# PSUM handed out bank by bank from one eight-bank tile, value heads packed 17 columns apart, and the attention and expert stages moved to other slots

A Trainium2 kernel in Tile, reviewed for correctness before it was run.

## The reference

~~~python
import numpy as np
import jax
import jax.numpy as jnp
def _softmax(x, axis=-1):
    return jax.nn.softmax(x, axis=axis)
def _gelu(x):
    return jax.nn.gelu(x, approximate=True)
def _silu(x):
    return jax.nn.silu(x)
def _sigmoid(x):
    return jax.nn.sigmoid(x)
def _layernorm(x, axis=-1, eps=1e-05):
    m = jnp.mean(x, axis=axis, keepdims=True)
    v = jnp.var(x, axis=axis, keepdims=True)
    return (x - m) / jnp.sqrt(v + eps)
def _scatter_add(tgt, idx, src, axis=0):
    return tgt.at[idx].add(src)
def _segment_sum(src, seg, n):
    return jax.ops.segment_sum(src, seg, n)
kernel_name = 'mk_seq_postln_d1_jaxref_r4_981e43'
def setup_inputs(seed: int=0):
    np.random.seed(seed)
    _w = jnp.asarray
    def _L0_attn_setup():
        import jax, jax.numpy as jnp
        import numpy as np
        import math
        N_HEAD = 16
        def _causal_attn(q, k, v):
            d_k = q.shape[-1]
            s = jnp.einsum('bhqd,bhkd->bhqk', q, k) / math.sqrt(d_k)
            L, S = (q.shape[-2], k.shape[-2])
            mask = jnp.tril(jnp.ones((L, S), dtype=bool))
            s = jnp.where(mask, s, -jnp.inf)
            a = jax.nn.softmax(s, axis=-1)
            return jnp.einsum('bhqk,bhkd->bhqd', a, v)
        key = jax.random.key(seed)
        ks = jax.random.split(key, 8)
        B, T, C = (2, 512, 256)
        scale = 0.02
        return {'x': jax.random.normal(ks[0], (B, T, C), dtype=jnp.float32), 'W_attn': jax.random.normal(ks[1], (C, 2 * C), dtype=jnp.float32) * scale, 'b_attn': jnp.zeros((2 * C,), dtype=jnp.float32), 'W_k2': jax.random.normal(ks[2], (C, C), dtype=jnp.float32) * scale, 'b_k2': jnp.zeros((C,), dtype=jnp.float32), 'W_proj': jax.random.normal(ks[3], (C, C), dtype=jnp.float32) * scale, 'b_proj': jnp.zeros((C,), dtype=jnp.float32)}
    _L0_attn_in = _L0_attn_setup()
    def _L0_ffn_setup():
        import jax, jax.numpy as jnp
        import numpy as np
        NUM_EXPERTS = 8
        HIDDEN = 256
        INTER = 256
        BATCH = 2
        SEQ = 256
        TOP_K = 2
        SWIGLU_ALPHA = 1.702
        LIMIT = 7.0
        def _grouped_mm(x, w, expert_ids):
            onehot = jax.nn.one_hot(expert_ids, w.shape[0], dtype=x.dtype)
            y_all = jnp.einsum('tk,ekn->etn', x, w)
            return jnp.einsum('te,etn->tn', onehot, y_all)
        def _gpt_oss_swiglu(x):
            gate = jnp.minimum(x[..., ::2], LIMIT)
            up = jnp.clip(x[..., 1::2], -LIMIT, LIMIT)
            glu = gate * jax.nn.sigmoid(gate * SWIGLU_ALPHA)
            return (up + 1.0) * glu
        key = jax.random.key(seed)
        ks = jax.random.split(key, 7)
        hidden_states = jax.random.normal(ks[0], (BATCH, SEQ, HIDDEN), jnp.float32)
        router_indices = jax.random.randint(ks[1], (BATCH * SEQ, TOP_K), 0, NUM_EXPERTS)
        routing_weights = jax.nn.softmax(jax.random.normal(ks[2], (BATCH * SEQ, NUM_EXPERTS), jnp.float32), axis=-1)
        scale = 0.02
        gate_up_proj = jax.random.normal(ks[3], (NUM_EXPERTS, HIDDEN, 2 * INTER), jnp.float32) * scale
        gate_up_proj_bias = jax.random.normal(ks[4], (NUM_EXPERTS, 2 * INTER), jnp.float32) * scale
        down_proj = jax.random.normal(ks[5], (NUM_EXPERTS, INTER, HIDDEN), jnp.float32) * scale
        down_proj_bias = jax.random.normal(ks[6], (NUM_EXPERTS, HIDDEN), jnp.float32) * scale
        return {'hidden_states': hidden_states, 'router_indices': router_indices, 'routing_weights': routing_weights, 'gate_up_proj': gate_up_proj, 'gate_up_proj_bias': gate_up_proj_bias, 'down_proj': down_proj, 'down_proj_bias': down_proj_bias}
    _L0_ffn_in = _L0_ffn_setup()
    _d = {'L0_attn_x': _L0_attn_in['x'], 'L0_attn_W_attn': _L0_attn_in['W_attn'], 'L0_attn_b_attn': _L0_attn_in['b_attn'], 'L0_attn_W_k2': _L0_attn_in['W_k2'], 'L0_attn_b_k2': _L0_attn_in['b_k2'], 'L0_attn_W_proj': _L0_attn_in['W_proj'], 'L0_attn_b_proj': _L0_attn_in['b_proj'], 'L0_ffn_router_indices': _L0_ffn_in['router_indices'], 'L0_ffn_routing_weights': _L0_ffn_in['routing_weights'], 'L0_ffn_gate_up_proj': _L0_ffn_in['gate_up_proj'], 'L0_ffn_gate_up_proj_bias': _L0_ffn_in['gate_up_proj_bias'], 'L0_ffn_down_proj': _L0_ffn_in['down_proj'], 'L0_ffn_down_proj_bias': _L0_ffn_in['down_proj_bias']}
    _x0 = _d['L0_attn_x']
    _d['L0_attn_x'] = jax.random.normal(jax.random.fold_in(jax.random.key(seed), 1), (32, 512, 256), dtype=_x0.dtype)
    del _x0
    return _d
def reference(L0_attn_x, L0_attn_W_attn, L0_attn_b_attn, L0_attn_W_k2, L0_attn_b_k2, L0_attn_W_proj, L0_attn_b_proj, L0_ffn_router_indices, L0_ffn_routing_weights, L0_ffn_gate_up_proj, L0_ffn_gate_up_proj_bias, L0_ffn_down_proj, L0_ffn_down_proj_bias):
    def _L0_attn_ref(x, W_attn, b_attn, W_k2, b_k2, W_proj, b_proj):
        import jax, jax.numpy as jnp
        import numpy as np
        import math
        N_HEAD = 16
        def _causal_attn(q, k, v):
            d_k = q.shape[-1]
            s = jnp.einsum('bhqd,bhkd->bhqk', q, k) / math.sqrt(d_k)
            L, S = (q.shape[-2], k.shape[-2])
            mask = jnp.tril(jnp.ones((L, S), dtype=bool))
            s = jnp.where(mask, s, -jnp.inf)
            a = jax.nn.softmax(s, axis=-1)
            return jnp.einsum('bhqk,bhkd->bhqd', a, v)
        B, T, C = x.shape
        H = N_HEAD
        d = C // H
        qk = x @ W_attn + b_attn
        q, k = (qk[..., :C], qk[..., C:])
        q = q.reshape(B, T, H, d).transpose(0, 2, 1, 3)
        k = k.reshape(B, T, H, d).transpose(0, 2, 1, 3)
        v = x.reshape(B, T, H, d).transpose(0, 2, 1, 3)
        y = _causal_attn(q, k, v)
        e = v[:, :, 1:, :] - y[:, :, :-1, :]
        k2 = (x[:, :-1] @ W_k2 + b_k2).reshape(B, T - 1, H, d).transpose(0, 2, 1, 3)
        q2 = q[:, :, 1:, :]
        y2 = _causal_attn(q2, k2, e)
        y2 = jnp.concatenate([jnp.zeros_like(y2[:, :, :1, :]), y2], axis=2)
        def proj(t):
            return t.transpose(0, 2, 1, 3).reshape(B, T, C) @ W_proj + b_proj
        return proj(y) + proj(y2)
    def _L0_ffn_ref(hidden_states, router_indices, routing_weights, gate_up_proj, gate_up_proj_bias, down_proj, down_proj_bias):
        import jax, jax.numpy as jnp
        import numpy as np
        NUM_EXPERTS = 8
        HIDDEN = 256
        INTER = 256
        BATCH = 2
        SEQ = 256
        TOP_K = 2
        SWIGLU_ALPHA = 1.702
        LIMIT = 7.0
        def _grouped_mm(x, w, expert_ids):
            onehot = jax.nn.one_hot(expert_ids, w.shape[0], dtype=x.dtype)
            y_all = jnp.einsum('tk,ekn->etn', x, w)
            return jnp.einsum('te,etn->tn', onehot, y_all)
        def _gpt_oss_swiglu(x):
            gate = jnp.minimum(x[..., ::2], LIMIT)
            up = jnp.clip(x[..., 1::2], -LIMIT, LIMIT)
            glu = gate * jax.nn.sigmoid(gate * SWIGLU_ALPHA)
            return (up + 1.0) * glu
        B = hidden_states.shape[0]
        H = hidden_states.shape[-1]
        x = hidden_states.reshape(-1, H)
        M = x.shape[0]
        top_k = router_indices.shape[1]
        num_experts = gate_up_proj.shape[0]
        topk_weights = jnp.take_along_axis(routing_weights, router_indices, axis=1)
        flat_experts = router_indices.reshape(-1)
        sort_idx = jnp.argsort(flat_experts)
        sorted_pos = sort_idx // top_k
        expert_sorted = flat_experts[sort_idx]
        grouped = x[sorted_pos]
        gate_up = _grouped_mm(grouped, gate_up_proj, expert_sorted)
        gate_up = gate_up + gate_up_proj_bias[expert_sorted]
        inter = _gpt_oss_swiglu(gate_up)
        down = _grouped_mm(inter, down_proj, expert_sorted)
        down = down + down_proj_bias[expert_sorted]
        down = down * topk_weights.reshape(-1)[sort_idx][:, None]
        out = jnp.zeros((M, H), x.dtype).at[sorted_pos].add(down)
        return out.reshape(B, -1, H)
    x = L0_attn_x
    x = _layernorm(x + _L0_attn_ref(x, L0_attn_W_attn, L0_attn_b_attn, L0_attn_W_k2, L0_attn_b_k2, L0_attn_W_proj, L0_attn_b_proj), axis=-1)
    x = _layernorm(x + _L0_ffn_ref(x, L0_ffn_router_indices, L0_ffn_routing_weights, L0_ffn_gate_up_proj, L0_ffn_gate_up_proj_bias, L0_ffn_down_proj, L0_ffn_down_proj_bias), axis=-1)
    return x
_drawn_inputs = setup_inputs
def setup_inputs(seed=0):
    import zlib
    import numpy as np
    out = dict(_drawn_inputs(seed))
    spreads = {'L0_attn_b_attn': (0.0, 0.8), 'L0_attn_b_k2': (0.0, 2.0), 'L0_attn_b_proj': (0.0, 0.1)}
    factors = {'L0_attn_W_attn': 8.0,
     'L0_attn_W_k2': 8.0,
     'L0_ffn_routing_weights': 8.0,
     'L0_ffn_gate_up_proj': 8.0,
     'L0_ffn_gate_up_proj_bias': 29.498,
     'L0_ffn_down_proj': 8.0,
     'L0_ffn_down_proj_bias': 200.0}
    for name, (base, spread) in spreads.items():
        noise = np.random.default_rng([zlib.crc32(name.encode()), seed]).standard_normal(out[name].shape)
        drawn = base * np.exp(spread * noise) if base else spread * noise
        out[name] = jnp.asarray(drawn.astype(out[name].dtype))
    for name, factor in factors.items():
        out[name] = (out[name] * factor).astype(out[name].dtype)
    return out
~~~

## The kernel before

This version passed the check below.

~~~python
from contextlib import ExitStack
from functools import partial
import concourse.bass as bass
import concourse.tile as tile
from concourse import mybir
from concourse.masks import make_identity
from concourse._compat import with_exitstack
F32 = mybir.dt.float32
BF16 = mybir.dt.bfloat16
I32 = mybir.dt.int32
AF = mybir.ActivationFunctionType
ALU = mybir.AluOpType
AX = mybir.AxisListType
P = 128
HD = 16
HS = 32
GH = 4
NH2 = 2
EPS = 1e-5
NEG = -3.0e38
ALPHA = 1.702
LIMIT = 7.0
@with_exitstack
def block_kernel(
    ctx: ExitStack,
    tc: tile.TileContext,
    x: bass.AP,
    xT: bass.AP,
    w_qkk2: bass.AP,
    b_qkk2: bass.AP,
    w_proj: bass.AP,
    b_proj: bass.AP,
    idx: bass.AP,
    rw: bass.AP,
    w_gu: bass.AP,
    b_gu: bass.AP,
    w_dn: bass.AP,
    b_dn: bass.AP,
    out: bass.AP,
):
    nc = tc.nc
    B, T, C = x.shape
    NB = T // P
    NC = C // P
    NG = C // (GH * HD)
    E = w_gu.shape[0]
    NF = w_gu.shape[3] // P
    M = idx.shape[0]
    assert M == T, "the experts' tokens are those of the first sequence"
    ctx.enter_context(tc.manual_schedule(engines={mybir.EngineType.PE}))
    const = ctx.enter_context(tc.tile_pool(name="const", bufs=1))
    seq = ctx.enter_context(tc.tile_pool(name="seq", bufs=2))
    grp = ctx.enter_context(tc.tile_pool(name="grp", bufs=3))
    work = ctx.enter_context(tc.tile_pool(name="work", bufs=2))
    small = ctx.enter_context(tc.tile_pool(name="small", bufs=4))
    psum = ctx.enter_context(tc.tile_pool(name="psum", bufs=4, space=bass.MemoryType.PSUM))
    def bank2(name):
        return psum.tile([P, 2, T], F32, tag="ps", name=name)
    wq_sb = const.tile([P, 3, NC, C], F32, name="wq_sb")
    for m in range(3):
        for c in range(NC):
            nc.sync.dma_start(
                wq_sb[:, m, c].rearrange("p (h d) -> p h d", d=HD),
                w_qkk2[m, c * P : (c + 1) * P].rearrange("p (h s) -> p h s", s=HS)[:, :, 0:HD],
            )
    bq_sb = const.tile([P, 3, NG], F32, name="bq_sb")
    nc.sync.dma_start(bq_sb, b_qkk2)
    bp_qk = const.tile([P, 3, NG // 2], F32, name="bp_qk")
    for h in range(2 * GH):
        nc.sync.dma_start(
            bp_qk[HD * h : HD * (h + 1)],
            b_qkk2[HS * (h % GH) : HS * (h % GH) + HD, :, h // GH :: 2],
        )
    q_t = [const.tile([P, T], F32, name=f"q_t{i}") for i in range(5)]
    kk_t = [const.tile([P, 2, T], F32, name=f"kk_t{i}") for i in range(6)]
    wp_sb = const.tile([P, NC, C], F32, name="wp_sb")
    nc.scalar.dma_start(wp_sb, w_proj.rearrange("(c p) f -> p c f", p=P))
    bp_sb = const.tile([P, C], F32, name="bp_sb")
    nc.scalar.dma_start(bp_sb, b_proj.broadcast_to([P, C]))
    bp2 = const.tile([P, C], F32, name="bp2")
    nc.vector.tensor_add(bp2, bp_sb, bp_sb)
    ident = const.tile([P, P], F32, name="ident")
    make_identity(nc, ident)
    mhalf = const.tile([P, NB], F32, name="mhalf")
    nc.gpsimd.memset(mhalf, -0.5)
    pick = const.tile([P, NB, P], BF16, name="pick")
    hide = const.tile([P, NB, 4, P], BF16, name="hide")
    nc.gpsimd.memset(pick, 0.0)
    nc.gpsimd.memset(hide, 0.0)
    for r in range(GH):
        rows = slice(HS * r, HS * (r + 1))
        for c in range(NB):
            nc.gpsimd.affine_select(
                pick[rows, c], pick[rows, c], pattern=[[-1, P]], compare_op=ALU.not_equal, fill=1.0,
                base=HS * c, channel_multiplier=1,
            )
            for k in range(4):
                nc.gpsimd.affine_select(
                    hide[rows, c, k], hide[rows, c, k], pattern=[[-1, P]], compare_op=ALU.is_ge, fill=NEG,
                    base=HS * c - k // 2, channel_multiplier=1,
                )
        nc.gpsimd.memset(hide[HS * r : HS * r + 1, 0, 3, 0:1], 0.0)
    v_pad = const.tile([P, NB, NG * GH, HS], F32, name="v_pad")
    e_pad = const.tile([P, NB, NG * GH, HS], F32, name="e_pad")
    for t in (v_pad, e_pad):
        nc.gpsimd.memset(t, 1.0)
    mx = [const.tile([P, NB, GH, HS], F32, name=f"mx{i}") for i in range(2)]
    for t in mx:
        nc.vector.memset(t, 0.0)
    zero = mx[0].rearrange("p n h s -> p (n h s)")
    for t in q_t:
        nc.scalar.activation(t, zero, AF.Identity, bias=bq_sb[:, 0, 0:1])
    for t in kk_t:
        for m in range(2):
            nc.scalar.activation(t[:, m], zero, AF.Identity, bias=bq_sb[:, 1 + m, 0:1])
    seqs = {}
    groups = {}
    def load(b):
        s = seqs[b] = {}
        s["xT"] = seq.tile([P, NC, T], F32, tag="xT", name=f"xT{b}")
        nc.sync.dma_start(s["xT"], xT[b].rearrange("(c p) t -> p c t", p=P))
        s["x"] = seq.tile([P, NB, C], F32, tag="x", name=f"x{b}")
        nc.sync.dma_start(s["x"], x[b].rearrange("(n p) c -> p n c", p=P))
    def load_next(b):
        s = seqs[b]
        s["xs"] = seq.tile([P, NB, C], F32, tag="xs", name=f"xs{b}")
        nc.sync.dma_start(s["xs"][:, 0 : NB - 1], x[b, 1 : T - P + 1].rearrange("(n p) c -> p n c", p=P))
        nc.sync.dma_start(s["xs"][0 : P - 1, NB - 1], x[b, T - P + 1 : T])
        nc.sync.dma_start(s["xs"][P - 1 : P, NB - 1], x[b, T - 1 : T])
    def prepare(n):
        b, g = divmod(n, NG)
        s = seqs[b]
        heads = slice(g * GH, (g + 1) * GH)
        nc.gpsimd.tensor_copy(
            v_pad[:, :, heads, 0:HD], s["x"].rearrange("p n (h d) -> p n h d", d=HD)[:, :, heads]
        )
    def project(two, m):
        b, half = divmod(two, NG // 2)
        ps = bank2(f"pj{two}_{m}")
        for c in range(NC):
            nc.tensor.matmul(
                ps[:, 0], wq_sb[:, m, c, half * P : (half + 1) * P], seqs[b]["xT"][:, c], start=(c == 0), stop=(c == NC - 1)
            )
        pk = work.tile([P, T], F32, tag=f"half{(two * 3 + m) % 2}", name=f"pk{two}_{m}", bufs=1)
        nc.scalar.activation(pk, ps[:, 0], AF.Identity, bias=bp_qk[:, m, half : half + 1])
        for k in range(2):
            n = 2 * two + k
            d = groups.setdefault(n, {})
            if m == 0:
                t = d["q"] = q_t[n % len(q_t)]
            else:
                d["kk"] = kk_t[n % len(kk_t)]
                t = d["kk"][:, m - 1]
            for h in range(GH):
                r = (GH * k + h) * HD
                nc.sync.dma_start(t[HS * h : HS * h + HD], pk[r : r + HD])
    units = [
        ([(3, 0, 1, 0)], 3, 1, (0, 1)),
        ([(2, 0, 1, 0), (0, 0, 1, 3)], 2, 1, (0, 2)),
        ([(1, 0, 2, 0)], 1, 2, (1, 3)),
        ([(3, 1, 1, 0)], 3, 1, (2, 3)),
        ([(2, 1, 1, 0), (0, 1, 1, 3)], 2, 1, (2, 4)),
    ]
    def maxima(n, u, pair):
        d = groups[n]
        parts, first, step, kinds = units[u]
        ps = bank2(f"sm{n}_{u}_{pair}")
        blocks = ps.rearrange("p h (k c) -> p h k c", c=P)
        work = []
        def mask(c, hh, rows):
            nc.tensor.matmul(
                blocks[:, hh, first::step, HS * c :],
                pick[rows, c],
                hide[rows, c, kinds[0] : kinds[1], HS * c :],
                start=(c == 0),
                stop=False,
            )
        for c in (0, *range(NB - 1, 0, -1)):
            work.append(((kinds[1] - kinds[0]) * (P - HS * c), partial(mask, c)))
        views = []
        def score(view, i, a, na, keys, stop, hh, rows):
            nc.tensor.matmul(
                view[:, hh, :, keys],
                d["q"][rows, i * P : (i + 1) * P],
                d["kk"][rows, a : a + na, keys],
                start=False,
                stop=stop,
            )
        for i, a, na, at in parts:
            nk = (i + 1) * P
            view = ps[:, :, at * P : at * P + na * nk].rearrange("p h (a k) -> p h a k", k=nk)
            views.append((view, mx[n % 2][:, i, NH2 * pair : NH2 * (pair + 1), HD + a : HD + a + na]))
            order = [slice(i * P, nk), slice(0, i * P)] if i else [slice(0, P)]
            for keys in order:
                stop = at == parts[-1][3] and keys == order[-1]
                work.append((4 * na * (keys.stop - keys.start), partial(score, view, i, a, na, keys, stop)))
        def largest():
            for view, to in views:
                nc.vector.tensor_reduce(to, view, AX.X, ALU.max)
        return work, largest
    def augment(n):
        d = groups[n]
        ps = bank2(f"mt{n}")
        for i in range(NB):
            nc.tensor.transpose(
                ps[:, 0, i * P : (i + 1) * P], mx[n % 2][:, i].rearrange("p h s -> p (h s)"), ident
            )
        d["qm"] = grp.tile([P, T], F32, tag="qm", name=f"qm{n}")
        nc.scalar.copy(d["qm"], ps[:, 0])
        nc.gpsimd.tensor_add(d["qm"], d["qm"], d["q"])
    banks = [
        [(0, 2, 0), (1, 2, 2)],
        [(1, 0, 0)],
        [(1, 1, 0), (1, 3, 3)],
        [(0, 0, 0)],
        [(0, 1, 0), (0, 3, 3)],
    ]
    def scores(n, u, pair):
        parts = [p for p in banks[u] if 0 <= n - p[0] < n_all]
        if not parts:
            return [], lambda: None
        ps = bank2(f"sc{n}_{u}_{pair}")
        pt = work.tile([P, NH2, T], F32, tag=f"pt{u}", name=f"pt{n}_{u}_{pair}")
        todo = []
        def score(d, a, j, at, hh, rows):
            nc.tensor.matmul(
                ps[:, hh, at * P : at * P + T - j * P],
                d["kk"][rows, a, j * P : (j + 1) * P],
                d["qm"][rows, j * P :],
                start=True,
                stop=True,
            )
        for a, j, at in parts:
            groups[n - a]["pt", a, j, pair] = pt[:, :, at * P : at * P + T - j * P]
            todo.append((4 * (T - j * P), partial(score, groups[n - a], a, j, at)))
        def exponentials():
            lo = parts[0][2] * P
            hi = parts[-1][2] * P + T - parts[-1][1] * P
            nc.scalar.activation(pt[:, :, lo:hi], ps[:, :, lo:hi], AF.Exp, scale=HD**-0.5)
            for a, j, at in parts:
                diag = pt[:, :, at * P : (at + 1) * P]
                nc.gpsimd.affine_select(
                    diag, diag, pattern=[[0, NH2], [1, P]], compare_op=ALU.is_ge, fill=0.0, base=-a,
                    channel_multiplier=-1,
                )
        return todo, exponentials
    def slot(n, u):
        streams = []
        for pair in range(2):
            sc = partial(scores, n - 2, u, pair)
            mm = partial(maxima, n, u, pair) if 0 <= n < n_all else lambda: ([], lambda: None)
            streams.append([mm, sc] if pair == 0 else [sc, mm])
        todo = []
        second = [(1, 0), (0, 0), (0, 1), (1, 1)]
        started, done = [-1, -1], [0, 0]
        for pair, k in second:
            products, after = streams[pair][k]()
            for m, (cost, emit) in enumerate(products):
                last = m == len(products) - 1
                todo.append((started[pair], len(todo), pair, emit, after if last else None))
                started[pair], done[pair] = done[pair], done[pair] + cost
        for _, _, pair, emit, after in sorted(todo, key=lambda t: t[:2]):
            for hh in range(NH2):
                h = NH2 * pair + hh
                emit(hh, slice(HS * h, HS * (h + 1)))
            if after:
                after()
    def values(n, a):
        b, g = divmod(n, NG)
        d = groups[n]
        vals = (v_pad, e_pad)[a]
        ps = bank2(f"av{n}_{a}")
        order = [0, 2, 1, 3] if a == 0 else [0, 1, 3, 2]
        for j in order:
            for h in range(GH):
                nc.tensor.matmul(
                    ps[HS * h : HS * (h + 1), 0, j * P :],
                    vals[:, j, g * GH + h, :],
                    d["pt", a, j, h // NH2][:, h % NH2],
                    start=(j == order[0]),
                    stop=(j == order[-1]),
                )
        avs = d["avs", a] = work.tile([P, T], F32, tag="avs", name=f"avs{n}_{a}")
        nc.scalar.copy(avs, ps[:, 0])
    def normalize(n, a):
        b, g = divmod(n, NG)
        d, s = groups[n], seqs[b]
        ps = bank2(f"yt{n}_{a}")
        for i in range(NB):
            nc.tensor.transpose(ps[:, 0, i * P : (i + 1) * P], d["avs", a][:, i * P : (i + 1) * P], ident)
        got = ps[:, 0].rearrange("p (n h s) -> p n h s", h=GH, s=HS)
        rden = small.tile([P, NB, GH], F32, tag="rden", name=f"rden{n}_{a}")
        sums = got[:, :, :, HD]
        if a:
            den = small.tile([P, NB, GH], F32, tag="den", name=f"den{n}")
            nc.vector.tensor_scalar_max(den, sums, 1e-30)
            sums = den
        nc.vector.reciprocal(rden, sums)
        rb = rden.unsqueeze(3).to_broadcast([P, NB, GH, HD])
        cols = slice(g * GH * HD, (g + 1) * GH * HD)
        def heads(t):
            return t[:, :, cols].rearrange("p n (h d) -> p n h d", d=HD)
        if a == 0:
            if g == 0:
                s["y"] = seq.tile([P, NB, C], F32, tag="y", name=f"y{b}")
            nc.vector.tensor_mul(heads(s["y"]), got[:, :, :, 0:HD], rb)
            nc.gpsimd.tensor_sub(e_pad[:, :, g * GH : (g + 1) * GH, 0:HD], heads(s["xs"]), heads(s["y"]))
        else:
            y2 = work.tile([P, NB, GH * HD], F32, tag="y2", name=f"y2_{n}")
            nc.vector.tensor_mul(y2.rearrange("p n (h d) -> p n h d", d=HD), got[:, :, :, 0:HD], rb)
            nc.gpsimd.tensor_add(s["y"][:, :, cols], s["y"][:, :, cols], y2)
            groups.pop(n)
    def norm(t, name):
        mv = small.tile([P, NB, 2], F32, tag="mv", name=f"mv{name}")
        for i in range(NB):
            stats = small.tile([P, nc.vector.BN_STATS_DIM], F32, tag="stats", name=f"st{name}_{i}")
            nc.vector.bn_stats(stats, t[:, i])
            nc.vector.bn_aggr(mv[:, i], stats)
        rstd = small.tile([P, NB], F32, tag="rstd", name=f"rs{name}")
        nc.gpsimd.tensor_scalar_add(rstd, mv[:, :, 1], EPS)
        nc.gpsimd.tensor_tensor(rstd, rstd, mhalf, ALU.pow)
        for i in range(NB):
            nc.vector.tensor_scalar(t[:, i], t[:, i], mv[:, i, 0:1], rstd[:, i : i + 1], ALU.subtract, ALU.mult)
    def second_norm(b, t):
        norm(t, f"b{b}")
        nc.sync.dma_start(out[b].rearrange("(n p) c -> p n c", p=P), t)
    def turn(b):
        s = seqs[b]
        s["xr"] = seq.tile([P, NB, C], F32, tag="xr", name=f"xr{b}", bufs=1)
        nc.sync.dma_start(s["xr"], x[b].rearrange("(n p) c -> p n c", p=P))
        nc.gpsimd.tensor_add(s["xr"], s["xr"], bp2.unsqueeze(1).to_broadcast([P, NB, C]))
        ysT = s["ysT"] = work.tile([P, NC, T], F32, tag="ysT", name=f"ysT{b}", bufs=1)
        ps = bank2(f"ys{b}")
        for c in range(NC):
            for i in range(NB):
                nc.tensor.transpose(ps[:, c, i * P : (i + 1) * P], s["y"][:, i, c * P : (c + 1) * P], ident)
        nc.scalar.copy(ysT, ps)
    def attended(b, half):
        s = seqs[b]
        if half == 0:
            pool = seq if b else const
            s["h"] = pool.tile([P, NB, C], F32, tag="h" if b else "h0", name=f"h{b}")
        ps = bank2(f"po{b}_{half}")
        two = slice(2 * half, 2 * half + 2)
        for i in range(2):
            for c in range(NC):
                nc.tensor.matmul(
                    ps[:, 0, i * C : (i + 1) * C],
                    s["ysT"][:, c, (2 * half + i) * P : (2 * half + i + 1) * P],
                    wp_sb[:, c],
                    start=(c == 0),
                    stop=(c == NC - 1),
                )
        nc.vector.tensor_add(
            s["h"][:, two], ps[:, 0].rearrange("p (i c) -> p i c", c=C), s["xr"][:, two]
        )
        if b:
            twice_normed(b, half)
        elif half:
            norm(s["h"], f"a{b}")
    def twice_normed(b, half):
        t = seqs[b]["h"]
        mv = small.tile([P, 2, 2], F32, tag="mv2", name=f"mv{b}_{half}")
        for k in range(2):
            stats = small.tile([P, nc.vector.BN_STATS_DIM], F32, tag="stats", name=f"st{b}_{half}_{k}")
            nc.vector.bn_stats(stats, t[:, 2 * half + k])
            nc.vector.bn_aggr(mv[:, k], stats)
        r = small.tile([P, 2], F32, tag="r2", name=f"r{b}_{half}")
        nc.gpsimd.tensor_scalar(r, mv[:, :, 1], 1.0 + EPS, EPS * EPS, ALU.mult, ALU.add)
        nc.gpsimd.tensor_tensor(r, r, mhalf[:, 0:2], ALU.pow)
        for k in range(2):
            i = 2 * half + k
            nc.gpsimd.tensor_scalar(t[:, i], t[:, i], mv[:, k, 0:1], r[:, k : k + 1], ALU.subtract, ALU.mult)
    def store(b):
        nc.sync.dma_start(out[b].rearrange("(n p) c -> p n c", p=P), seqs.pop(b)["h"])
    moe = {}
    def route():
        ids = const.tile([P, NB, 2], I32, name="ids")
        nc.gpsimd.dma_start(ids, idx.rearrange("(n p) k -> p n k", p=P))
        idf = const.tile([P, NB, 2], F32, name="idf")
        nc.vector.tensor_copy(idf, ids)
        rws = const.tile([P, NB, E], F32, name="rws")
        nc.gpsimd.dma_start(rws, rw.rearrange("(n p) e -> p n e", p=P))
        num = const.tile([P, E], I32, name="num")
        nc.gpsimd.iota(num, pattern=[[1, E]], base=0, channel_multiplier=0)
        numf = const.tile([P, E], F32, name="numf")
        nc.vector.tensor_copy(numf, num)
        wt = moe["w"] = const.tile([P, NB, E], F32, name="wt")
        hit = const.tile([P, NB, E], F32, name="hit")
        for i in range(NB):
            nc.vector.tensor_scalar(hit[:, i], numf, idf[:, i, 0:1], None, ALU.is_equal)
            nc.vector.scalar_tensor_tensor(wt[:, i], numf, idf[:, i, 1:2], hit[:, i], ALU.is_equal, ALU.add)
        nc.vector.tensor_mul(wt, wt, rws)
        moe["b_gu"] = const.tile([P, E, 2, NF], F32, name="b_gu_sb")
        nc.gpsimd.dma_start(moe["b_gu"], b_gu)
        moe["ones"] = const.tile([1, P], F32, name="ones")
        nc.vector.memset(moe["ones"], 1.0)
        moe["acc"] = const.tile([P, NB, C], F32, name="acc")
    def turn_tokens():
        moe["xT"] = const.tile([P, NC, T], F32, name="x1T")
        ps = bank2("x1T_ps")
        for c in range(NC):
            for i in range(NB):
                nc.tensor.transpose(ps[:, c, i * P : (i + 1) * P], seqs[0]["h"][:, i, c * P : (c + 1) * P], ident)
        nc.vector.tensor_copy(moe["xT"], ps)
    def load_expert(e):
        gu = moe["gu", e] = seq.tile([P, NC, 2, NF * P], F32, tag="gu", name=f"gu{e}")
        nc.sync.dma_start(gu, w_gu[e].rearrange("(c p) k f -> p c k f", p=P))
        dn = moe["dn", e] = seq.tile([P, NF, C], F32, tag="dn", name=f"dn{e}", bufs=1)
        nc.sync.dma_start(dn, w_dn[e].rearrange("(f p) c -> p f c", p=P))
        bd = moe["b_dn", e] = seq.tile([1, C], F32, tag="bd", name=f"bd{e}")
        nc.sync.dma_start(bd, b_dn[:, e])
    def hidden(e, f):
        if f == 0:
            moe["h", e] = work.tile([P, NF, T], F32, tag="hid", name=f"hid{e}", bufs=1)
        ps = bank2(f"gu{e}_{f}")
        half = []
        for k in range(2):
            for c in range(NC):
                nc.tensor.matmul(
                    ps[:, k],
                    moe["gu", e][:, c, k, f * P : (f + 1) * P],
                    moe["xT"][:, c],
                    start=(c == 0),
                    stop=(c == NC - 1),
                )
        for k in range(2):
            t = work.tile([P, T], F32, tag=f"half{k}", name=f"hf{e}_{f}_{k}", bufs=1)
            nc.vector.tensor_scalar(t, ps[:, k], moe["b_gu"][:, e, k, f : f + 1], LIMIT, ALU.add, ALU.min)
            half.append(t)
        gate, up = half
        sig = work.tile([P, T], F32, tag="sig", name=f"sig{e}_{f}", bufs=1)
        nc.scalar.activation(sig, gate, AF.Sigmoid, scale=ALPHA)
        nc.gpsimd.tensor_mul(sig, sig, gate)
        nc.vector.tensor_scalar(up, up, -LIMIT, 1.0, ALU.max, ALU.add)
        nc.gpsimd.tensor_mul(moe["h", e][:, f], sig, up)
    def down(e):
        ps = bank2(f"dn{e}").rearrange("p b (i c) -> p (b i) c", c=C)
        for i in range(NB):
            nc.tensor.matmul(ps[:, i], moe["ones"], moe["b_dn", e], start=True, stop=False)
            for f in range(NF):
                nc.tensor.matmul(
                    ps[:, i], moe["h", e][:, f, i * P : (i + 1) * P], moe["dn", e][:, f], start=False, stop=(f == NF - 1)
                )
        for i in range(NB):
            nc.vector.scalar_tensor_tensor(
                moe["acc"][:, i],
                ps[:, i],
                moe["w"][:, i, e : e + 1],
                (moe["acc"] if e else seqs[0]["h"])[:, i],
                ALU.mult,
                ALU.add,
            )
    n_all = B * NG
    first_expert = 2 * NG + 2
    def step(n):
        ready = lambda k: 0 <= k < n_all
        rest = [[] for _ in units]
        b, r = divmod(n, NG)
        if r == 1 and b + 1 < B:
            load(b + 1)
        if r == 3 and b + 1 < B:
            load_next(b + 1)
        if ready(n):
            prepare(n)
        if ready(n - 1):
            rest[3].append(lambda: augment(n - 1))
        if ready(n - 3):
            rest[1].append(lambda: normalize(n - 3, 0))
            rest[3].append(lambda: values(n - 3, 1))
            rest[4].append(lambda: normalize(n - 3, 1))
        two = n // 2 + 1
        if ready(2 * two):
            for m, s in [(0, 1)] if n % 2 == 0 else [(1, 1), (2, 2)]:
                rest[s].append(lambda m=m: project(two, m))
        if ready(n - 2):
            rest[4].append(lambda: values(n - 2, 0))
        b, r = divmod(n - 4, NG)
        if r == NG - 1 and 0 <= b < B:
            rest[2].append(lambda: turn(b))
        b2, r2 = divmod(n - 5, NG)
        if r2 == NG - 1 and 0 <= b2 < B:
            rest[0].append(lambda: attended(b2, 0))
            rest[2].append(lambda: attended(b2, 1))
        b3, r3 = divmod(n - 6, NG)
        if r3 == NG - 1 and 1 <= b3 < B:
            rest[1].append(lambda: store(b3))
        e = n - first_expert
        if e == -1:
            rest[4] += [route, turn_tokens, lambda: load_expert(0)]
        if 0 <= e < E:
            if e + 1 < E:
                load_expert(e + 1)
            rest[0].append(lambda: hidden(e, 0))
            rest[2].append(lambda: hidden(e, 1))
            rest[4].append(lambda: down(e))
        if e == E:
            rest[4].append(lambda: second_norm(0, moe["acc"]))
        for s in range(len(units)):
            slot(n, s)
            for f in rest[s]:
                f()
    load(0)
    load_next(0)
    for m in range(3):
        project(0, m)
    for n in range(max(n_all + 6, first_expert + E + 1)):
        step(n)
def kernel(
    L0_attn_x,
    L0_attn_W_attn,
    L0_attn_b_attn,
    L0_attn_W_k2,
    L0_attn_b_k2,
    L0_attn_W_proj,
    L0_attn_b_proj,
    L0_ffn_router_indices,
    L0_ffn_routing_weights,
    L0_ffn_gate_up_proj,
    L0_ffn_gate_up_proj_bias,
    L0_ffn_down_proj,
    L0_ffn_down_proj_bias,
):
    import numpy as np
    import concourse.bacc as bacc
    from concourse.bass_utils import run_bass_kernel_spmd
    x = np.asarray(L0_attn_x)
    B, T, C = x.shape
    NH = C // HD
    def heads_apart(w):
        w = w.reshape(*w.shape[:-1], NH, HD)
        pad = np.zeros((*w.shape[:-1], HS - HD), w.dtype)
        w = np.concatenate([w, pad], axis=-1)
        return w.reshape(*w.shape[:-2], NH * HS)
    w_attn, w_k2 = np.asarray(L0_attn_W_attn), np.asarray(L0_attn_W_k2)
    b_attn, b_k2 = np.asarray(L0_attn_b_attn), np.asarray(L0_attn_b_k2)
    w_qkk2 = np.stack([heads_apart(w) for w in (w_attn[:, :C], w_attn[:, C:], w_k2)])
    b_qkk2 = np.stack([heads_apart(v) for v in (b_attn[:C], b_attn[C:], b_k2)])
    by_head = b_qkk2.reshape(3, NH, HS)
    by_head[1, :, HD] = -1.0
    by_head[2, :, HD + 1] = -1.0
    b_qkk2 = b_qkk2.reshape(3, -1, P).transpose(2, 0, 1)
    gu, gub = np.asarray(L0_ffn_gate_up_proj), np.asarray(L0_ffn_gate_up_proj_bias)
    E, I = gu.shape[0], gu.shape[2] // 2
    w_gu = gu.reshape(E, C, I, 2).transpose(0, 1, 3, 2)
    b_gu = gub.reshape(E, I // P, P, 2).transpose(2, 0, 3, 1)
    arrays = {
        "x": x,
        "xT": x.transpose(0, 2, 1),
        "w_qkk2": w_qkk2,
        "b_qkk2": b_qkk2,
        "w_proj": L0_attn_W_proj,
        "b_proj": np.asarray(L0_attn_b_proj).reshape(1, C),
        "idx": L0_ffn_router_indices,
        "rw": L0_ffn_routing_weights,
        "w_gu": w_gu,
        "b_gu": b_gu,
        "w_dn": L0_ffn_down_proj,
        "b_dn": np.asarray(L0_ffn_down_proj_bias).reshape(1, E, C),
    }
    arrays = {f"in_{k}": np.ascontiguousarray(v) for k, v in arrays.items()}
    nc = bacc.Bacc("TRN2", target_bir_lowering=False, num_devices=1)
    args = [
        nc.dram_tensor(k, a.shape, mybir.dt.from_np(a.dtype), kind="ExternalInput").ap() for k, a in arrays.items()
    ]
    out = nc.dram_tensor("out_0", (B, T, C), F32, kind="ExternalOutput").ap()
    with tile.TileContext(nc) as tc:
        block_kernel(tc, *args, out)
    r = run_bass_kernel_spmd(nc, [arrays], core_ids=[0])
    return r.results[0]["out_0"]
~~~

## The change

The change replaces four two-bank PSUM slots with one tile covering all eight banks and a ring counter, so that work needing one bank no longer holds two. Value and error heads are stored 17 columns apart, and each 32-column stationary read runs on into the next head, whose surplus output rows nobody reads. The saved SBUF pays for two more probability buffers, so value products, normalization, projections and output stages can move to later or better balanced slots. Expert weights become single-buffered and are reloaded right after their last use.

~~~diff
--- before.py
+++ after.py
@@ -17,8 +17,9 @@
 GH = 4
 NH2 = 2
 EPS = 1e-5
 NEG = -3.0e38
+HV = HD + 1
 ALPHA = 1.702
 LIMIT = 7.0
 @with_exitstack
 def block_kernel(
@@ -52,11 +53,21 @@
     seq = ctx.enter_context(tc.tile_pool(name="seq", bufs=2))
     grp = ctx.enter_context(tc.tile_pool(name="grp", bufs=3))
     work = ctx.enter_context(tc.tile_pool(name="work", bufs=2))
     small = ctx.enter_context(tc.tile_pool(name="small", bufs=4))
-    psum = ctx.enter_context(tc.tile_pool(name="psum", bufs=4, space=bass.MemoryType.PSUM))
-    def bank2(name):
-        return psum.tile([P, 2, T], F32, tag="ps", name=name)
+    psum = ctx.enter_context(tc.tile_pool(name="psum", bufs=1, space=bass.MemoryType.PSUM))
+    banks_of = psum.tile([P, 8, T], F32, name="banks")
+    taken = [0]
+    def take(n):
+        got = [(taken[0] + k) % 8 for k in range(n)]
+        taken[0] += n
+        return got
+    def bank():
+        return banks_of[:, take(1)[0]]
+    def together(got, apart=False):
+        if not apart and got[1] == got[0] + 1:
+            return [(slice(0, NH2), banks_of[:, got[0] : got[1] + 1])]
+        return [(slice(k, k + 1), banks_of[:, b : b + 1]) for k, b in enumerate(got)]
     wq_sb = const.tile([P, 3, NC, C], F32, name="wq_sb")
     for m in range(3):
         for c in range(NC):
             nc.sync.dma_start(
@@ -74,12 +85,11 @@
     q_t = [const.tile([P, T], F32, name=f"q_t{i}") for i in range(5)]
     kk_t = [const.tile([P, 2, T], F32, name=f"kk_t{i}") for i in range(6)]
     wp_sb = const.tile([P, NC, C], F32, name="wp_sb")
     nc.scalar.dma_start(wp_sb, w_proj.rearrange("(c p) f -> p c f", p=P))
-    bp_sb = const.tile([P, C], F32, name="bp_sb")
-    nc.scalar.dma_start(bp_sb, b_proj.broadcast_to([P, C]))
     bp2 = const.tile([P, C], F32, name="bp2")
-    nc.vector.tensor_add(bp2, bp_sb, bp_sb)
+    nc.scalar.dma_start(bp2, b_proj.broadcast_to([P, C]))
+    nc.vector.tensor_add(bp2, bp2, bp2)
     ident = const.tile([P, P], F32, name="ident")
     make_identity(nc, ident)
     mhalf = const.tile([P, NB], F32, name="mhalf")
     nc.gpsimd.memset(mhalf, -0.5)
@@ -99,10 +109,10 @@
                     hide[rows, c, k], hide[rows, c, k], pattern=[[-1, P]], compare_op=ALU.is_ge, fill=NEG,
                     base=HS * c - k // 2, channel_multiplier=1,
                 )
         nc.gpsimd.memset(hide[HS * r : HS * r + 1, 0, 3, 0:1], 0.0)
-    v_pad = const.tile([P, NB, NG * GH, HS], F32, name="v_pad")
-    e_pad = const.tile([P, NB, NG * GH, HS], F32, name="e_pad")
+    v_pad = const.tile([P, NB, NG * GH * HV + HS - HV], F32, name="v_pad")
+    e_pad = const.tile([P, NB, NG * GH * HV + HS - HV], F32, name="e_pad")
     for t in (v_pad, e_pad):
         nc.gpsimd.memset(t, 1.0)
     mx = [const.tile([P, NB, GH, HS], F32, name=f"mx{i}") for i in range(2)]
     for t in mx:
@@ -112,8 +122,10 @@
         nc.scalar.activation(t, zero, AF.Identity, bias=bq_sb[:, 0, 0:1])
     for t in kk_t:
         for m in range(2):
             nc.scalar.activation(t[:, m], zero, AF.Identity, bias=bq_sb[:, 1 + m, 0:1])
+    def by_head(t):
+        return t[:, :, 0 : NG * GH * HV].rearrange("p n (h s) -> p n h s", s=HV)
     seqs = {}
     groups = {}
     def load(b):
         s = seqs[b] = {}
@@ -131,19 +143,19 @@
         b, g = divmod(n, NG)
         s = seqs[b]
         heads = slice(g * GH, (g + 1) * GH)
         nc.gpsimd.tensor_copy(
-            v_pad[:, :, heads, 0:HD], s["x"].rearrange("p n (h d) -> p n h d", d=HD)[:, :, heads]
+            by_head(v_pad)[:, :, heads, 0:HD], s["x"].rearrange("p n (h d) -> p n h d", d=HD)[:, :, heads]
         )
     def project(two, m):
         b, half = divmod(two, NG // 2)
-        ps = bank2(f"pj{two}_{m}")
+        ps = bank()
         for c in range(NC):
             nc.tensor.matmul(
-                ps[:, 0], wq_sb[:, m, c, half * P : (half + 1) * P], seqs[b]["xT"][:, c], start=(c == 0), stop=(c == NC - 1)
+                ps, wq_sb[:, m, c, half * P : (half + 1) * P], seqs[b]["xT"][:, c], start=(c == 0), stop=(c == NC - 1)
             )
         pk = work.tile([P, T], F32, tag=f"half{(two * 3 + m) % 2}", name=f"pk{two}_{m}", bufs=1)
-        nc.scalar.activation(pk, ps[:, 0], AF.Identity, bias=bp_qk[:, m, half : half + 1])
+        nc.scalar.activation(pk, ps, AF.Identity, bias=bp_qk[:, m, half : half + 1])
         for k in range(2):
             n = 2 * two + k
             d = groups.setdefault(n, {})
             if m == 0:
@@ -163,51 +175,55 @@
     ]
     def maxima(n, u, pair):
         d = groups[n]
         parts, first, step, kinds = units[u]
-        ps = bank2(f"sm{n}_{u}_{pair}")
-        blocks = ps.rearrange("p h (k c) -> p h k c", c=P)
+        got = take(NH2)
+        blocks = [banks_of[:, b].rearrange("p (k c) -> p k c", c=P) for b in got]
         work = []
         def mask(c, hh, rows):
             nc.tensor.matmul(
-                blocks[:, hh, first::step, HS * c :],
+                blocks[hh][:, first::step, HS * c :],
                 pick[rows, c],
                 hide[rows, c, kinds[0] : kinds[1], HS * c :],
                 start=(c == 0),
                 stop=False,
             )
         for c in (0, *range(NB - 1, 0, -1)):
             work.append(((kinds[1] - kinds[0]) * (P - HS * c), partial(mask, c)))
         views = []
-        def score(view, i, a, na, keys, stop, hh, rows):
+        def part(view, i, na, at):
+            nk = (i + 1) * P
+            return view[:, :, at * P : at * P + na * nk].rearrange("p h (a k) -> p h a k", k=nk)
+        def score(i, a, na, at, keys, stop, hh, rows):
             nc.tensor.matmul(
-                view[:, hh, :, keys],
+                part(banks_of[:, got[hh] : got[hh] + 1], i, na, at)[:, 0, :, keys],
                 d["q"][rows, i * P : (i + 1) * P],
                 d["kk"][rows, a : a + na, keys],
                 start=False,
                 stop=stop,
             )
         for i, a, na, at in parts:
             nk = (i + 1) * P
-            view = ps[:, :, at * P : at * P + na * nk].rearrange("p h (a k) -> p h a k", k=nk)
-            views.append((view, mx[n % 2][:, i, NH2 * pair : NH2 * (pair + 1), HD + a : HD + a + na]))
+            for heads, view in together(got):
+                to = mx[n % 2][:, i, NH2 * pair : NH2 * (pair + 1), HD + a : HD + a + na]
+                views.append((part(view, i, na, at), to[:, heads]))
             order = [slice(i * P, nk), slice(0, i * P)] if i else [slice(0, P)]
             for keys in order:
                 stop = at == parts[-1][3] and keys == order[-1]
-                work.append((4 * na * (keys.stop - keys.start), partial(score, view, i, a, na, keys, stop)))
+                work.append((4 * na * (keys.stop - keys.start), partial(score, i, a, na, at, keys, stop)))
         def largest():
             for view, to in views:
                 nc.vector.tensor_reduce(to, view, AX.X, ALU.max)
         return work, largest
     def augment(n):
         d = groups[n]
-        ps = bank2(f"mt{n}")
+        ps = bank()
         for i in range(NB):
             nc.tensor.transpose(
-                ps[:, 0, i * P : (i + 1) * P], mx[n % 2][:, i].rearrange("p h s -> p (h s)"), ident
+                ps[:, i * P : (i + 1) * P], mx[n % 2][:, i].rearrange("p h s -> p (h s)"), ident
             )
         d["qm"] = grp.tile([P, T], F32, tag="qm", name=f"qm{n}")
-        nc.scalar.copy(d["qm"], ps[:, 0])
+        nc.scalar.copy(d["qm"], ps)
         nc.gpsimd.tensor_add(d["qm"], d["qm"], d["q"])
     banks = [
         [(0, 2, 0), (1, 2, 2)],
         [(1, 0, 0)],
@@ -218,14 +234,14 @@
     def scores(n, u, pair):
         parts = [p for p in banks[u] if 0 <= n - p[0] < n_all]
         if not parts:
             return [], lambda: None
-        ps = bank2(f"sc{n}_{u}_{pair}")
-        pt = work.tile([P, NH2, T], F32, tag=f"pt{u}", name=f"pt{n}_{u}_{pair}")
+        got = take(NH2)
+        pt = work.tile([P, NH2, T], F32, tag=f"pt{u}", name=f"pt{n}_{u}_{pair}", bufs=4 if u == 0 else 2)
         todo = []
         def score(d, a, j, at, hh, rows):
             nc.tensor.matmul(
-                ps[:, hh, at * P : at * P + T - j * P],
+                banks_of[:, got[hh], at * P : at * P + T - j * P],
                 d["kk"][rows, a, j * P : (j + 1) * P],
                 d["qm"][rows, j * P :],
                 start=True,
                 stop=True,
@@ -235,9 +251,10 @@
             todo.append((4 * (T - j * P), partial(score, groups[n - a], a, j, at)))
         def exponentials():
             lo = parts[0][2] * P
             hi = parts[-1][2] * P + T - parts[-1][1] * P
-            nc.scalar.activation(pt[:, :, lo:hi], ps[:, :, lo:hi], AF.Exp, scale=HD**-0.5)
+            for heads, view in together(got, apart=pair == 1):
+                nc.scalar.activation(pt[:, heads, lo:hi], view[:, :, lo:hi], AF.Exp, scale=HD**-0.5)
             for a, j, at in parts:
                 diag = pt[:, :, at * P : (at + 1) * P]
                 nc.gpsimd.affine_select(
                     diag, diag, pattern=[[0, NH2], [1, P]], compare_op=ALU.is_ge, fill=0.0, base=-a,
@@ -268,28 +285,28 @@
     def values(n, a):
         b, g = divmod(n, NG)
         d = groups[n]
         vals = (v_pad, e_pad)[a]
-        ps = bank2(f"av{n}_{a}")
+        ps = bank()
         order = [0, 2, 1, 3] if a == 0 else [0, 1, 3, 2]
         for j in order:
             for h in range(GH):
                 nc.tensor.matmul(
-                    ps[HS * h : HS * (h + 1), 0, j * P :],
-                    vals[:, j, g * GH + h, :],
+                    ps[HS * h : HS * (h + 1), j * P :],
+                    vals[:, j, (g * GH + h) * HV : (g * GH + h) * HV + HS],
                     d["pt", a, j, h // NH2][:, h % NH2],
                     start=(j == order[0]),
                     stop=(j == order[-1]),
                 )
         avs = d["avs", a] = work.tile([P, T], F32, tag="avs", name=f"avs{n}_{a}")
-        nc.scalar.copy(avs, ps[:, 0])
+        nc.scalar.copy(avs, ps)
     def normalize(n, a):
         b, g = divmod(n, NG)
         d, s = groups[n], seqs[b]
-        ps = bank2(f"yt{n}_{a}")
-        for i in range(NB):
-            nc.tensor.transpose(ps[:, 0, i * P : (i + 1) * P], d["avs", a][:, i * P : (i + 1) * P], ident)
-        got = ps[:, 0].rearrange("p (n h s) -> p n h s", h=GH, s=HS)
+        ps = bank()
+        for i in range(NB):
+            nc.tensor.transpose(ps[:, i * P : (i + 1) * P], d["avs", a][:, i * P : (i + 1) * P], ident)
+        got = ps.rearrange("p (n h s) -> p n h s", h=GH, s=HS)
         rden = small.tile([P, NB, GH], F32, tag="rden", name=f"rden{n}_{a}")
         sums = got[:, :, :, HD]
         if a:
             den = small.tile([P, NB, GH], F32, tag="den", name=f"den{n}")
@@ -303,11 +320,11 @@
         if a == 0:
             if g == 0:
                 s["y"] = seq.tile([P, NB, C], F32, tag="y", name=f"y{b}")
             nc.vector.tensor_mul(heads(s["y"]), got[:, :, :, 0:HD], rb)
-            nc.gpsimd.tensor_sub(e_pad[:, :, g * GH : (g + 1) * GH, 0:HD], heads(s["xs"]), heads(s["y"]))
+            nc.gpsimd.tensor_sub(by_head(e_pad)[:, :, g * GH : (g + 1) * GH, 0:HD], heads(s["xs"]), heads(s["y"]))
         else:
-            y2 = work.tile([P, NB, GH * HD], F32, tag="y2", name=f"y2_{n}")
+            y2 = work.tile([P, NB, GH * HD], F32, tag="y2", name=f"y2_{n}", bufs=1)
             nc.vector.tensor_mul(y2.rearrange("p n (h d) -> p n h d", d=HD), got[:, :, :, 0:HD], rb)
             nc.gpsimd.tensor_add(s["y"][:, :, cols], s["y"][:, :, cols], y2)
             groups.pop(n)
     def norm(t, name):
@@ -329,31 +346,31 @@
         s["xr"] = seq.tile([P, NB, C], F32, tag="xr", name=f"xr{b}", bufs=1)
         nc.sync.dma_start(s["xr"], x[b].rearrange("(n p) c -> p n c", p=P))
         nc.gpsimd.tensor_add(s["xr"], s["xr"], bp2.unsqueeze(1).to_broadcast([P, NB, C]))
         ysT = s["ysT"] = work.tile([P, NC, T], F32, tag="ysT", name=f"ysT{b}", bufs=1)
-        ps = bank2(f"ys{b}")
         for c in range(NC):
+            ps = bank()
             for i in range(NB):
-                nc.tensor.transpose(ps[:, c, i * P : (i + 1) * P], s["y"][:, i, c * P : (c + 1) * P], ident)
-        nc.scalar.copy(ysT, ps)
+                nc.tensor.transpose(ps[:, i * P : (i + 1) * P], s["y"][:, i, c * P : (c + 1) * P], ident)
+            nc.scalar.copy(ysT[:, c], ps)
     def attended(b, half):
         s = seqs[b]
         if half == 0:
             pool = seq if b else const
             s["h"] = pool.tile([P, NB, C], F32, tag="h" if b else "h0", name=f"h{b}")
-        ps = bank2(f"po{b}_{half}")
+        ps = bank()
         two = slice(2 * half, 2 * half + 2)
         for i in range(2):
             for c in range(NC):
                 nc.tensor.matmul(
-                    ps[:, 0, i * C : (i + 1) * C],
+                    ps[:, i * C : (i + 1) * C],
                     s["ysT"][:, c, (2 * half + i) * P : (2 * half + i + 1) * P],
                     wp_sb[:, c],
                     start=(c == 0),
                     stop=(c == NC - 1),
                 )
         nc.vector.tensor_add(
-            s["h"][:, two], ps[:, 0].rearrange("p (i c) -> p i c", c=C), s["xr"][:, two]
+            s["h"][:, two], ps.rearrange("p (i c) -> p i c", c=C), s["xr"][:, two]
         )
         if b:
             twice_normed(b, half)
         elif half:
@@ -397,56 +414,57 @@
         nc.vector.memset(moe["ones"], 1.0)
         moe["acc"] = const.tile([P, NB, C], F32, name="acc")
     def turn_tokens():
         moe["xT"] = const.tile([P, NC, T], F32, name="x1T")
-        ps = bank2("x1T_ps")
         for c in range(NC):
+            ps = bank()
             for i in range(NB):
-                nc.tensor.transpose(ps[:, c, i * P : (i + 1) * P], seqs[0]["h"][:, i, c * P : (c + 1) * P], ident)
-        nc.vector.tensor_copy(moe["xT"], ps)
-    def load_expert(e):
-        gu = moe["gu", e] = seq.tile([P, NC, 2, NF * P], F32, tag="gu", name=f"gu{e}")
+                nc.tensor.transpose(ps[:, i * P : (i + 1) * P], seqs[0]["h"][:, i, c * P : (c + 1) * P], ident)
+            nc.vector.tensor_copy(moe["xT"][:, c], ps)
+    def load_hidden(e):
+        gu = moe["gu", e] = seq.tile([P, NC, 2, NF * P], F32, tag="gu", name=f"gu{e}", bufs=1)
         nc.sync.dma_start(gu, w_gu[e].rearrange("(c p) k f -> p c k f", p=P))
+    def load_down(e):
         dn = moe["dn", e] = seq.tile([P, NF, C], F32, tag="dn", name=f"dn{e}", bufs=1)
         nc.sync.dma_start(dn, w_dn[e].rearrange("(f p) c -> p f c", p=P))
-        bd = moe["b_dn", e] = seq.tile([1, C], F32, tag="bd", name=f"bd{e}")
+        bd = moe["b_dn", e] = seq.tile([1, C], F32, tag="bd", name=f"bd{e}", bufs=1)
         nc.sync.dma_start(bd, b_dn[:, e])
     def hidden(e, f):
         if f == 0:
             moe["h", e] = work.tile([P, NF, T], F32, tag="hid", name=f"hid{e}", bufs=1)
-        ps = bank2(f"gu{e}_{f}")
         half = []
         for k in range(2):
+            ps = bank()
             for c in range(NC):
                 nc.tensor.matmul(
-                    ps[:, k],
+                    ps,
                     moe["gu", e][:, c, k, f * P : (f + 1) * P],
                     moe["xT"][:, c],
                     start=(c == 0),
                     stop=(c == NC - 1),
                 )
-        for k in range(2):
             t = work.tile([P, T], F32, tag=f"half{k}", name=f"hf{e}_{f}_{k}", bufs=1)
-            nc.vector.tensor_scalar(t, ps[:, k], moe["b_gu"][:, e, k, f : f + 1], LIMIT, ALU.add, ALU.min)
+            nc.vector.tensor_scalar(t, ps, moe["b_gu"][:, e, k, f : f + 1], LIMIT, ALU.add, ALU.min)
             half.append(t)
         gate, up = half
         sig = work.tile([P, T], F32, tag="sig", name=f"sig{e}_{f}", bufs=1)
         nc.scalar.activation(sig, gate, AF.Sigmoid, scale=ALPHA)
         nc.gpsimd.tensor_mul(sig, sig, gate)
         nc.vector.tensor_scalar(up, up, -LIMIT, 1.0, ALU.max, ALU.add)
         nc.gpsimd.tensor_mul(moe["h", e][:, f], sig, up)
     def down(e):
-        ps = bank2(f"dn{e}").rearrange("p b (i c) -> p (b i) c", c=C)
-        for i in range(NB):
-            nc.tensor.matmul(ps[:, i], moe["ones"], moe["b_dn", e], start=True, stop=False)
+        ps = [bank() for _ in range(NB * C // T)]
+        ps = [b[:, k : k + C] for b in ps for k in range(0, T, C)]
+        for i in range(NB):
+            nc.tensor.matmul(ps[i], moe["ones"], moe["b_dn", e], start=True, stop=False)
             for f in range(NF):
                 nc.tensor.matmul(
-                    ps[:, i], moe["h", e][:, f, i * P : (i + 1) * P], moe["dn", e][:, f], start=False, stop=(f == NF - 1)
+                    ps[i], moe["h", e][:, f, i * P : (i + 1) * P], moe["dn", e][:, f], start=False, stop=(f == NF - 1)
                 )
         for i in range(NB):
             nc.vector.scalar_tensor_tensor(
                 moe["acc"][:, i],
-                ps[:, i],
+                ps[i],
                 moe["w"][:, i, e : e + 1],
                 (moe["acc"] if e else seqs[0]["h"])[:, i],
                 ALU.mult,
                 ALU.add,
@@ -462,39 +480,40 @@
         if r == 3 and b + 1 < B:
             load_next(b + 1)
         if ready(n):
             prepare(n)
-        if ready(n - 1):
-            rest[3].append(lambda: augment(n - 1))
-        if ready(n - 3):
-            rest[1].append(lambda: normalize(n - 3, 0))
-            rest[3].append(lambda: values(n - 3, 1))
-            rest[4].append(lambda: normalize(n - 3, 1))
         two = n // 2 + 1
         if ready(2 * two):
-            for m, s in [(0, 1)] if n % 2 == 0 else [(1, 1), (2, 2)]:
+            for m, s in [(0, 0)] if n % 2 == 0 else [(1, 0), (2, 3)]:
                 rest[s].append(lambda m=m: project(two, m))
-        if ready(n - 2):
-            rest[4].append(lambda: values(n - 2, 0))
+        if ready(n - 3):
+            rest[1].append(lambda: values(n - 3, 0))
+            rest[2].append(lambda: normalize(n - 3, 0))
+            rest[4].append(lambda: values(n - 3, 1))
+        if ready(n - 1):
+            rest[2].append(lambda: augment(n - 1))
+        if ready(n - 4):
+            rest[2].append(lambda: normalize(n - 4, 1))
         b, r = divmod(n - 4, NG)
         if r == NG - 1 and 0 <= b < B:
-            rest[2].append(lambda: turn(b))
+            rest[4].append(lambda: turn(b))
         b2, r2 = divmod(n - 5, NG)
         if r2 == NG - 1 and 0 <= b2 < B:
-            rest[0].append(lambda: attended(b2, 0))
-            rest[2].append(lambda: attended(b2, 1))
+            for h in range(2):
+                rest[3].append(lambda h=h: attended(b2, h))
         b3, r3 = divmod(n - 6, NG)
         if r3 == NG - 1 and 1 <= b3 < B:
             rest[1].append(lambda: store(b3))
         e = n - first_expert
         if e == -1:
-            rest[4] += [route, turn_tokens, lambda: load_expert(0)]
+            rest[4] += [route, turn_tokens, lambda: load_hidden(0), lambda: load_down(0)]
         if 0 <= e < E:
-            if e + 1 < E:
-                load_expert(e + 1)
             rest[0].append(lambda: hidden(e, 0))
             rest[2].append(lambda: hidden(e, 1))
             rest[4].append(lambda: down(e))
+            if e + 1 < E:
+                rest[2].append(lambda: load_hidden(e + 1))
+                rest[4].append(lambda: load_down(e + 1))
         if e == E:
             rest[4].append(lambda: second_norm(0, moe["acc"]))
         for s in range(len(units)):
             slot(n, s)
~~~

## The check

The check is the build for the chip, then a run in the instruction-level simulator with its race detector on. The run must end, and the outputs must be finite and agree with the reference within bounds. The ways it can end:

A. it passes
B. a data race: two accesses to the same memory (SBUF, PSUM or DRAM) that nothing orders, a PSUM bank conflict among them
C. a semaphore race: a wait that different increments can meet, or an increment or clear that is not ordered with a wait and can change what the wait sees
D. deadlock or hang: instructions wait on each other for ever, whether the build finds the cycle, the simulator stops, or the run times out
E. NaN or inf turns up in an output or on the way
F. wrong values: finite, but they differ from the reference by more than the check allows
G. a read of memory that was never written or still holds another tile's data, or an access out of bounds
H. the build refuses the kernel: no space, an operand or instruction that the hardware rules do not allow, or a check of the builder such as low-precision accumulation
I. the chip stops the program with an error

## The review, before the run

**PSUM ring.** `take` never checks that a bank is free, so safety rests on program order plus Tile's dependency tracking. A slot calls `take(NH2)` at most four times, which is eight distinct banks. Every `after()` is emitted before the slot returns. Each function in `rest` takes one bank (`down` takes two), and emits its readers before the next take. No bank is therefore handed out before its previous reader is in the trace. The next PE write follows that read through same-bank tracking inside the one tile.

The tile is 8 × 2 KiB, exactly the PSUM the four old slots used. A wrapped pair such as [7, 0] fails `got[1] == got[0] + 1` and is read as two one-bank views, with matching `to[:, heads]` and `pt[:, heads, lo:hi]`.

**Accumulation bits.** By the Trainium skill's PSUM page, a starting matmul clears bits over the whole bank in the quadrants it writes. The `c == 0` mask writes all 128 partitions, so scores with `start=False` overwrite stale columns and add only on mask columns. The two heads of a pair use different banks. `down` and `attended` finish one column group before starting the next in that bank.

**Probability slots.** PE order is manual, so each of these slots must be freed by a PE instruction that comes before any PE instruction that waits for the slot's next write.
- `pt0` of step N is read by `values(N-3, 1)` in step N and by `values(N-2, 0)` after slot 1 of step N+1. Step N+1 allocates two more first, so four are live and `bufs=4` suffices. Step N+2 finds step N's pair free.
- `pt3` and `pt4` of step N-1 are last read after slot 1 of step N, before slots 3 and 4 refill them.
- `pt1` and `pt2` are read at the end of their own step.

**Other slots.**
- `avs`: `values(m,0)` follows `normalize(m-1,0)`. `values(m,1)` after slot 4 follows `normalize(m-1,1)` after slot 2. Two suffice.
- `qm`: written at m+1, last read at m+3 slot 2. Three suffice.
- `gu`, `dn` and `bd` with one buffer: reloads come after `hidden(e,1)` and `down(e)`.
- `q_t`: a tile's next projection is traced at m+2 or later, after `augment(m)` at m+1. `kk_t` is rewritten at m+4 or later, after scores end at m+3.

**Packed heads.** The row is 16·17 + 15 = 287 columns, and head 15 reads 255:287, in bounds. Column 16 of each head stays 1.0. Spill rows 17..31 hold finite neighbour values or initial ones, and `normalize` reads only `0:HD` and `HD`. The spill adds overlaps with `prepare` and the `e_pad` subtraction of the next group. The tracker orders these in trace order, with no cycle.

**Stage order.** `normalize(n-4,1)` after slot 2 precedes `turn(b)` after slot 4 of the same step. `attended` is one step later, and `store` the step after that. Step 133 is the last and stores sequence 31. `groups.pop` happens at m+4, after the last `values`. Sequence 0's norm ends at step 8, and `turn_tokens` runs at step 9.

**Uninitialised reads.** At the edges `pt0` has one part, and `lo:hi` is 0:256 or 256:512, exactly what was scored. Other PSUM reads cover written columns.

**Space.** Two more `pt0` buffers add 8 KiB. Pads, `bp_sb`, `y2`, `gu` and `bd` save about 14 KiB.

**Numerics.** The arithmetic is unchanged. The in-place doubling of `bp2` follows its DMA.

**Least trusted place:** the one `banks_of` tile. Reuse that went through slot releases now depends wholly on per-bank access history over a long trace, including two-bank reads. A lapse there would be a race.

Chances: A 0.86, B 0.04, C 0.005, D 0.03, E 0.005, F 0.025, G 0.01, H 0.02, I 0.005.

Forecast: A

## The result

The version passed the check. It also gave the right result on a Trainium2 chip.

## Why

The version holds because every reuse has its last reader earlier in code order, and PE is issued in exactly that order.

**The bank ring.** `take` returns `(taken[0] + k) % 8` and checks nothing. In `slot`, the four calls in `second` each take two banks before any product is emitted, so a full slot holds exactly eight distinct banks. All `after()` calls are emitted before `slot` returns. Functions in `rest` run after it and emit their readers before anything else takes a bank.

A reused bank therefore always has its old reader earlier in the trace, and the dependency tracking makes the PE write wait for that reader. A ninth bank taken inside a slot could have broken this. The trace could then show a new write before the old read, an order that the tracking would keep (not run).

**Probability buffers.** `values(n, 0)` used to run after slot 4 of step n+2 and now runs after slot 1 of step n+3, through `rest[1].append(lambda: values(n - 3, 0))`. The pair of `pt0` tiles written in step N is thus still needed when slot 0 of step N+1 writes two more. The code gives four: `bufs=4 if u == 0 else 2`.

With two, the exponential in slot 0 of step N+1 would wait for a `values` product that PE issues only after slot 1. Slot 1 goes round all eight banks, so PE would itself wait for the bank that this exponential has not read. That is a cycle (not run). `pt3` and `pt4` need only two buffers, because slots 3 and 4 come after that `values` call.

**Packed heads.** The ones column sits at offset 16 of each 17-column head, so output row `HD` is still the sum. Rows 17 to 31 carry the next head's first 15 columns or, for head 15, the spare tail, and `normalize` reads only `0:HD` and `HD`. Head 15 reads columns 255 to 286, and the row has 16·17 + 15 = 287, all set by `nc.gpsimd.memset(t, 1.0)`. Without `+ HS - HV` that slice would run past the row.

For g below 3, the fourth head's spill reads group g+1's columns. For group m they are read in step m+3. `prepare(m + 5)` overwrites those of `v_pad` at step m+5, and `normalize(m + 1, 0)` those of `e_pad` at step m+4.

**Accumulation.** Banks pass between unlike uses, as the old slots did, but each matmul use starts with a `start=True` product in every quadrant it writes; the transposes show no flag in the code. In `maxima` it is the `c == 0` mask over all 128 rows. In `values` each head owns one quadrant, and its first product covers all 512 columns.

**Single-buffered weights.** `load_hidden(e + 1)` is appended to `rest[2]` after `hidden(e, 1)`, and `load_down(e + 1)` to `rest[4]` after `down(e)`. Both reloads follow the last read in code.

**Closures.** `lambda h=h: attended(b2, h)` binds the half. Unbound, both calls would run half 1, and `s["h"]` would never be made.

**Space.** Two more `pt0` tiles cost 8 KiB per partition, against about 14 KiB saved.

**Not settled.** No variant with a part left out is shown, so the slips above are reasoned from the code. Nothing shown measures speed.

## On a chip

The Trainium skill's PSUM page describes bank collisions that raise an error on hardware and accumulation bits that an earlier kernel leaves behind. Here the version also gave the right result on a Trainium2 chip, and the code sets its bits with a `start=True` product in every matmul use of a bank. How many chip runs were made is not shown.

## The review in hindsight

The forecast was right. Two steps decided it. One was the ring count: "A slot calls `take(NH2)` at most four times, which is eight distinct banks", joined to the point that a slot's readers are emitted before it returns and each later function's before the next take. The other was the step-by-step count of `pt0`, which showed that the moved `values` call needs exactly the four buffers given.

There are two real gaps and one loose count: `hidden`, `turn` and `turn_tokens` also take two banks, though one at a time with the reader between. The tags `half0` and `half1`, with one buffer each, are shared by `project` and `hidden`, and `project` moved to other slots, yet the review never walked them. They are safe: for its slot, each new first write waits only for DMAs or elementwise work traced earlier.

The spill overlap was closed with "The tracker orders these in trace order, with no cycle" and no step numbers. The reads at m+3 against the writes at m+4 and m+5 would have shown it.

## What to carry to other kernels

When slots with releases give way to a hand-kept ring over one tile, count the most entries that are ever taken with their readers not yet emitted, and compare that with the ring's size. When a consumer moves later, recount the live tiles of each tag step by step, above all on an engine whose order is fixed. When rows are packed so that a read runs into its neighbour, check that the last row's tail is allocated and written, and that no consumer uses the surplus.
